# A change to a kernel

A Trainium2 kernel in raw Bass. Each change is traced through the code before it is run; then its result is given, and at the end why.

## The inputs

The reference program's inputs, by name, type and shape:

~~~text
x: float32 [6250, 128]
src: int32 [200000]
dst: int32 [200000]
edge_attr_64: float32 [200000, 64]
L0_gnn_W_e: float32 [64, 128]
L0_gnn_b_e: float32 [128]
L0_gnn_eps: float32 [1]
L0_gnn_W1: float32 [128, 256]
L0_gnn_b1: float32 [256]
L0_gnn_gamma: float32 [256]
L0_gnn_beta: float32 [256]
L0_gnn_W2: float32 [256, 128]
L0_gnn_b2: float32 [128]
L1_gnn_W0: float32 [128, 128]
L1_gnn_b0: float32 [128]
L1_gnn_W1: float32 [128, 128]
L1_gnn_b1: float32 [128]
L1_gnn_W2: float32 [128, 128]
L1_gnn_b2: float32 [128]
~~~

## The kernel

This version passes the check below. Parts that the changes do not touch are left out, as marked.

~~~python
from contextlib import ExitStack
import concourse.bass as bass
from concourse import mybir
F32 = mybir.dt.float32
F32R = mybir.dt.float32r
BF16 = mybir.dt.bfloat16
F16 = mybir.dt.float16
U8 = mybir.dt.uint8
U16 = mybir.dt.uint16
I32 = mybir.dt.int32
ALU = mybir.AluOpType
ACT = mybir.ActivationFunctionType
AX_X = mybir.AxisListType.X
P = 128
J = 8
GE = P * J
W = 72
R = 4
D = 20
DP = D // 4
HP = 4
HQ = HP // 2
ROWP = HP + 2
XB = 5
RB = 24
LB = 4
RE = 2
RING = 5
BEHIND = 2
ENDS = "DAPDADAPDADAP"
TAKEN = 4
SLOTS = 3
ODD = 5
FLAG_STEP = 20
EARLY = 20
PC = 7
CB = 25
BY_DVE = 4
WIDE = 2
TOP12 = -4096
MAGIC = 12582912.0
NIBBLES = 0x0F0F
ONE_BITS = 127 * 2.0 ** 23
FIELD_BITS = 4 * 2.0 ** 23
FREE_COL = 500
DIAG_AT = 16
DIAG = 184
IN_TABLE = "the tables hold offsets of these banks and blocks, made from node numbers below N"
def cdiv(a, b):
    return -(-a // b)
def build(nc, E, x_flat, x_rows, x_cols, src_slots, src_chunks, dst_rows, dst_slots, dst_chunks, edge_cols, we_rows, be_row, par_cols,
          w1_rows, w2_rows, wg_rows, b2_row, out):
    N, F = out.shape
    FE = edge_cols.shape[1] // 2
    H = w1_rows.shape[1]
    NT = cdiv(N, P)
    NP = NT * P
    NL = N - (NT - 1) * P
    KW = cdiv(N, W)
    NA = max(NP, KW * W) + W
    G = cdiv(E, GE)
    GF = E // GE
    REST = E - GF * GE
    LASTJ = cdiv(REST, P)
    G1 = G - P
    CH = G * J
    NCHK = cdiv(E, P)
    HC = NT * DP
    HB = NT * D
    NBLK = cdiv(N, D)
    LOOPS = NBLK * D
    NPR = cdiv(E, 2 * P)
    PIECES = NT // PC
    NCB = cdiv(NBLK, CB)
    LASTC = N - CB * D * (NCB - 1)
    NB = cdiv(N, 512)
    NB4 = cdiv(NT, 4)
# ... lines 78 to 80 left out
    hws = nc.dram_tensor("hws_scratch", (NP, F), F32)
    x1s = nc.dram_tensor("x1_spill", (NP, F), F32)
    degs = nc.dram_tensor("degree_scratch", (NT, P), F32)
    tscr = nc.dram_tensor("table_scratch", (2 * P, 4 * HP), I32)
    adj = nc.dram_tensor("adjacency", (P, NBLK + 8, HB), U8)
    with ExitStack() as ctx:
        def sb(name, shape, dt=F32):
            return ctx.enter_context(nc.sbuf_tensor(name, shape, dt))
        def sem(name):
            return ctx.enter_context(nc.semaphore(name))
        def here():
            return cdiv(nc.sbuf_base, 32) * 32
# ... lines 93 to 132 left out
        bank = sb("bank", [P, 2, 3 * HP + HQ])
# ... lines 134 to 143 left out
        work = sb("work", [P, 7614])
        xn_at = here()
        xn = sb("xn", [P, NT, F])
        dead_end = nc.sbuf_base
        acc_at = here()
        acc = sb("acc", [P, 2, NA])
        z_at = here()
        z = sb("z", [P, 2, NP])
        hT = z[:, 0, :]
        dinv_r = acc[:, 1, 0:NP]
        zf = z[:, :, :].rearrange("p a n -> p (a n)")
        gath = work[:, 0:R * J * F].rearrange("p (r j f) -> p r j f", r=R, j=J)
# ... lines 156 to 181 left out
        taken_low = taken_all.bitcast(U16).rearrange("p s a (n two) -> p s a n two", two=2)[:, :, :, 0:taken_row, 0]
        assert full_at + SLOTS * 2 * HC <= 7614 and taken_at + TAKEN * ODD * (taken_row + 2) <= 10112 and ODD * taken_row == 2 * HC
        wide_at = dead_at
        rowt_at = cdiv(wide_at + WIDE * PC * CB * D * 4, 32) * 32
        halves_at = rowt_at + 2 * 2 * 2048
        halves = nc.alloc_sbuf_tensor_at("halves", [P, 2, NT, F], F32R, offset=halves_at)
        rowt = nc.alloc_sbuf_tensor_at("rowt", [P, 2, 512], F32, offset=rowt_at)
        cut = nc.alloc_sbuf_tensor_at("cut", [P, 2, 512], F32, offset=rowt_at + 4096)
        wide = nc.alloc_sbuf_tensor_at("wide", [P, WIDE, PC, CB * D], F32R, offset=wide_at)
        counts = [nc.alloc_sbuf_tensor_at(f"counts{i}", [P, CB, HB], U8, offset=at)
                  for i, at in enumerate((acc_at, z_at + NP * 4))]
        x1b = z[:, 1, :].rearrange("p (t f) -> p t f", t=NT)
        ends_at = (onehot_at, onehot_at + 4 * F * 4, halves_at + 2 * NT * F * 4)
        last_rows = [nc.alloc_sbuf_tensor_at(f"last_rows{i}", [P, 4, F], F32, offset=at) for i, at in enumerate(ends_at)]
        assert 2 * 4 * F * 4 <= 2 * J * W * 4 and ends_at[2] + 4 * F * 4 <= dead_end
        assert halves_at + NT * F * 4 <= xn_at and halves_at + 2 * NT * F * 4 <= dead_end and CB * HB <= NP * 4
        psE0 = ctx.enter_context(nc.psum_tensor("psE0", [P, J, P], F32))
        psA = ctx.enter_context(nc.psum_tensor("psA", [P, 5, 512], F32))
        psS = ctx.enter_context(nc.psum_tensor("psS", [P, 512], F32))
        psT0 = psA[:, 4, :]
        psE = [psE0, psA[:, 0:2, :].rearrange("p b (a e) -> p (b a) e", e=P)]
        psT = [psT0, psA[:, 2, :]]
        ring = psA[:, :, :].rearrange("p b n -> p (b n)")
        win = psS[:, 0:2 * W].rearrange("p (a w) -> p a w", a=2)
        x_in = sem("x_in")
        idx_in = [sem(f"idx_in{i}") for i in range(2)]
        cols_in = sem("cols_in")
        dst_in = sem("dst_in")
# ... lines 210 to 283 left out
        wide_used2 = sem("wide_used2")
# ... lines 285 to 288 left out
        d_split = sem("d_split")
        d_out = sem("d_out")
        d_h = sem("d_h")
# ... lines 292 to 310 left out
        N_CONST = 9
        N_PAR = 4
        POOLE = [mybir.EngineType.Pool]
        SPE = [mybir.EngineType.SP]
        ACTE = [mybir.EngineType.Activation]
        PEE = [mybir.EngineType.PE]
        DVEE = [mybir.EngineType.DVE]
        STEP_E, STEP_O, STEP_C, STEP_V, STEP_S = range(5)
        def number(engines, ap, low, high):
            return nc.values_load(ap, engines=engines, min_val=low, max_val=high,
                                  skip_runtime_bounds_check_because=IN_TABLE)
        def numbers(engines, ap, low, high):
            return nc.values_load_multi_w_load_instructions(ap, engines=engines, min_val=low, max_val=high,
                                                            skip_runtime_bounds_check_because=IN_TABLE)[1]
        def apart(eng):
            eng.sem_inc(passed, 1)
        def either(eng, engines, k, general_path):
            eng.wait_ge(flag_ok, k + 1)
            general = number(engines, flag_i[0:1, k:k + 1], 0, 1)
            with eng.If(general):
                general_path(eng)
            with eng.Else():
                apart(eng)
        def columns(g):
            return J if g < GF else LASTJ
        def unit(lay, b, c):
            return (lay * NCB + b) * PIECES + c
        def tiles_of(b):
            return [t for t in range(NT) if min((P * t + P - 1) // (CB * D), NCB - 1) == b]
        def alone(q):
            return q < PIECES or WIDE <= q % (NCB * PIECES) < PIECES
        def shares_ve(q):
            return sum(not alone(k) for k in range(q + 1))
        def ready_after(c):
            return min((PC * c + PC - 1) // 4 + 1, NB4 - 1)
        def blocks_in(b):
            return min(CB, NBLK - CB * b)
        def widen(q, b, t0, t1):
            nb = blocks_in(b)
            to = wide[:, q % WIDE, t0:t1, 0:nb * D].rearrange("p a (k d) -> p a k d", d=D // 2)
            c = q % PIECES
            fro = of_sources(b_slot(q), 0, nb, PC * c + t0, PC * c + t1).rearrange("p k (a d) -> p a k d", d=D // 2)
            return to, fro
        def of_sources(slot, k0, k1, t0, t1):
            return counts[slot][:, k0:k1, :].rearrange("p k (h n) -> p (k h) n", h=2)[:, :, t0 * (D // 2):t1 * (D // 2)]
        def b_slot(q):
            return (q // PIECES) % 2
        def store_rows(sp, b):
            tiles = tiles_of(b)
            sp.wait_ge(e_ok, b + 1)
            whole = [t for t in tiles if t < NT - 1]
            sp.dma_start(out[whole[0] * P:(whole[-1] + 1) * P, :].rearrange("(t p) f -> p t f", p=P),
                         last_rows[b % 3][:, 0:len(whole), :]).then_inc(e_out[b % 3], 16)
            if tiles[-1] == NT - 1:
                sp.dma_start(out[(NT - 1) * P:N, :], last_rows[b % 3][0:NL, len(tiles) - 1, :]).then_inc(e_out[b % 3], 16)
        def load_ea(sp, g):
            if g >= RE:
                sp.wait_ge(edge_mm, g - RE + 1)
            sp.dma_start(eaT[:, g % RE, :, :], edge_cols[g, :, :, :]).then_inc(ea_in[g % RE], 16)
# ... lines 370 to 377 left out
        def general_index_loads(sp, sems, with_src):
            sp.dma_start(g_dst, dst_slots[:, :, :]).then_inc(sems["dst"], 16)
            if with_src:
                sp.dma_start(idx[:, :, :], src_slots[:, :, :]).then_inc(sems["idx"], 16)
        def no_edges(ve, done):
            ve.memset(rel[P // 2:P, GF, LASTJ - 1:LASTJ], -1.0).then_inc(done, 1)
            ve.memset(rel[:, GF, LASTJ:J], -1.0).then_inc(done, 1)
        def general_groups(eng, body):
            with eng.Fori(0, GF) as g:
                body(g, P)
            body(GF, P)
        def general_stage(act, sems, at, g, n):
            act.wait_ge(sems["done"], at * KW + g * KW + 1)
            act.activation(g_stage[0:n, :], idx[0:n, bass.ds(g, 1), :].rearrange("p a j -> p (a j)"), ACT.Copy
                           ).then_inc(sems["stage"], 1)
        def general_gather(gp, sems, table, at, g, n, landed):
            gp.wait_ge(sems["stage"], at + g + 1)
            apart(gp)
            for j in range(J):
                gp.indirect_dma_start(g_rows[0:n, j, :], None, table, bass.IndirectOffsetOnAxis(ap=g_stage[0:n, j:j + 1], axis=0)
                                      ).then_inc(landed, 16)
        def edge_columns(pe, slot, n, halves_done=2):
            for half in range(halves_done):
                pe.matmul(psE0[0:n, 4 * half:4 * half + 4, :].rearrange("p j f -> p (j f)"), ones_b[:, 0:n],
                          edge_bias[:, :, :].rearrange("p j f -> p (j f)"), start=True, stop=True)
                for q in range(2 * half, 2 * half + 2):
                    mm = pe.matmul(psE0[0:n, 2 * q:2 * q + 2, :].rearrange("p j f -> p (j f)"), eaT[:, slot, q, 0:n], we[:, :],
                                   start=False, stop=True, skip_group_check=True)
            return mm
        def general_window_mm(pe, sems, at, g, n, degrees):
            with pe.Fori(0, KW) as k:
                pe.wait_ge(sems["hot"], at * KW + g * KW + k + 1)
                pe.wait_ge(sems["done"], at * KW + g * KW + k + 1)
                for j in range(J):
                    mm = pe.matmul(psS[:, 0:W], g_rows[0:n, j, :], onehot[0:n, 0, j, :], start=(j == 0), stop=(j == J - 1))
                if degrees:
                    high = onehot[0:n, 0, :, :].bitcast(BF16).rearrange("p j (w h) -> p j w h", h=2)
                    for j in range(J):
                        mm = pe.matmul(psS[:, W:2 * W], ones_b[0:n, :], high[:, j, :, 1], start=(j == 0), stop=(j == J - 1))
                mm.then_inc(sems["mm"], 1)
# ... lines 418 to 432 left out
        def general_sum_sp(sp):
            general_index_loads(sp, sem_s, False)
            sp.wait_ge(win_added, G)
            sp.dma_start(acc[:, 0, 0:NP], x_cols[:, :]).then_inc(sem_s["cols"], 16)
            def body(g, n):
                sp.wait_ge(sem_s["done"], g * KW + 1)
                part = edge_cols[bass.ds(g, 1), :, :, :].rearrange("a k j p -> k (a j p)")
                sp.dma_start(eaT[:, 0, :, :].rearrange("k j p -> k (j p)"), part).then_inc(sem_s["ea"], 16)
            general_groups(sp, body)
            sp.wait_ge(sem_s["done"], G * KW + 1)
        def general_sum_pool(gp):
            general_groups(gp, lambda g, n: general_gather(gp, sem_s, x_flat[:, :], 0, g, n, sem_s["rows"]))
        def general_sum_act(act):
            def body(g, n):
                general_stage(act, sem_s, 0, g, n)
                act.wait_ge(sem_s["sum"], g + 1)
                act.activation(g_rows[0:n, :, :], g_rows[0:n, :, :], ACT.Relu).then_inc(sem_s["msg"], 1)
            general_groups(act, body)
        def general_sum_pe(pe):
            def body(g, n):
                pe.wait_ge(sem_s["ea"], 16 * g + 16)
                edge_columns(pe, 0, n).then_inc(sem_s["prod"], 1)
                pe.wait_ge(sem_s["msg"], g + 1)
                apart(pe)
                general_window_mm(pe, sem_s, 0, g, n, True)
            general_groups(pe, body)
            pe.wait_ge(sem_s["done"], G * KW + 1)
        def general_sum_ve(ve):
# ... lines 461 to 465 left out
            ve.wait_ge(sem_s["cols"], 16)
            ve.tensor_scalar(acc[:, 0, 0:NP], acc[:, 0, 0:NP], one_eps[:, 0:1], None, ALU.mult).then_inc(sem_s["agg0"], 1)
            ve.wait_ge(sem_s["agg0"], 1)
            ve.wait_ge(sem_s["zero"], 1)
# ... lines 470 to 472 left out
            def body(g, n):
                ve.wait_ge(sem_s["rows"], 16 * J * g + 16 * J)
                ve.wait_ge(sem_s["prod"], g + 1)
                ve.tensor_tensor(g_rows[0:n, :, :], psE0[0:n, :, :], g_rows[0:n, :, :], ALU.add).then_inc(sem_s["sum"], 1)
                ve.wait_ge(sem_s["done"], g * KW + 1)
                general_window_add(ve, sem_s, 0, g, n, True)
            general_groups(ve, body)
            ve.wait_ge(sem_s["done"], G * KW + 1)
        def general_layers_sp(sp):
            general_index_loads(sp, sem_g, True)
            sp.wait_ge(wide_ve, shares_ve(unit(2, NCB - 1, PIECES - 1)))
            sp.wait_ge(wide_act, unit(2, NCB - 1, PIECES))
            sp.dma_start(x1b[:, :, :], x1s[:, :].rearrange("(t p) f -> p t f", p=P)).then_inc(x1_back, 16)
            for lay in range(3):
# ... lines 487 to 501 left out
        def general_layers_pool(gp):
            for lay in range(3):
                gp.wait_ge(sem_g["table"], (lay + 1) * (16 * NB4))
                general_groups(gp, lambda g, n: general_gather(gp, sem_g, hws[:, :], lay * G, g, n, sem_g[f"rows{lay}"]))
            gp.wait_ge(move_ok, 1)
            for b in range(NB4):
                if ENDS[b] == "P":
                    for t in range(4 * b, min(4 * b + 4, NT)):
                        ins = gp.tensor_scalar(x1b[:, t, :], x1b[:, t, :], rstd[:, t:t + 1], shift[:, t:t + 1], ALU.mult, ALU.add)
                    ins.then_inc(fp_ok, 1)
# ... lines 512 to 558 left out
                def body(g, n):
                    pe.wait_ge(sem_g[f"rows{lay}"], 16 * J * g + 16 * J)
                    apart(pe)
                    general_window_mm(pe, sem_g, lay * G, g, n, False)
# ... lines 563 to 633 left out
        def _(sp):
# ... lines 635 to 647 left out
            def store(w, at):
                sp.wait_ge(apart_ok, w + 1)
                if w >= 1:
                    sp.wait_ge(stored[(w - 1) % SLOTS], 16 * ((w - 1) // SLOTS + 1))
                sp.dma_start(adj[:, bass.ds(at, 2), :].rearrange("p a n -> p (a n)"),
                             full[:, w % SLOTS, :, :, :].rearrange("p b h n -> p (b h n)").bitcast(U8)).then_inc(stored[w % SLOTS], 16)
# ... lines 654 to 665 left out
            either(sp, SPE, 0, general_sum_sp)
            sp.dma_start(degs[:, :], acc[0:1, 1, 0:NP].rearrange("o (t p) -> o t p", p=P)).then_inc(deg_out, 16)
            sp.wait_ge(deg_out, 16)
            sp.dma_start(degt[:, :], degs[:, :]).then_inc(deg_in, 16)
            for i in range(SLOTS):
                sp.wait_ge(stored[i], 16 * ((HQ * G + SLOTS - 1 - i) // SLOTS))
            for lay in range(3):
                for b in range(NCB):
# ... lines 674 to 683 left out
                    if q >= 2 * PIECES:
                        sp.wait_ge(wide_ve, shares_ve(q - PIECES - 1))
                        sp.wait_ge(wide_act, q - PIECES)
                    nb = blocks_in(b)
                    sp.dma_start(counts[b_slot(q)][:, 0:nb, :], adj[:, CB * b + 2:CB * b + 2 + nb, :]).then_inc(a_in[b_slot(q)], 16)
                    if lay == 2 and b >= 3:
                        store_rows(sp, b - 3)
# ... lines 691 to 696 left out
        def _(gp):
# ... lines 698 to 727 left out
            gp.wait_ge(x1_out, 16 * NB4)
            gp.wait_ge(d_split, 3 * NB4)
            def load_rows(b):
                tiles = tiles_of(b)
                if b >= 3:
                    gp.wait_ge(e_out[b % 3], 16 * (b // 3))
                gp.dma_start(last_rows[b % 3][:, 0:len(tiles), :],
                             x1s[tiles[0] * P:(tiles[-1] + 1) * P, :].rearrange("(t p) f -> p t f", p=P)).then_inc(e_in[b % 3], 16)
# ... lines 736 to 747 left out
        def _(act):
# ... lines 749 to 754 left out
            act.dma_start(dst_s, dst_slots[:, :, :]).then_inc(slots_in, 16)
            act.dma_start(acc[:, 0, 0:NP], x_cols[:, :]).then_inc(cols_in, 16)
            act.dma_start(w1[:, :], w1_rows[:, :]).then_inc(par_in, 16)
            act.dma_start(w2[:, :, :], w2_rows[:, :, :]).then_inc(par_in, 16)
            act.dma_start(wg[:, :, :], wg_rows[:, :, :]).then_inc(par_in, 16)
            act.dma_start(b2r[:, :], b2_row.partition_broadcast(P)).then_inc(par_in, 16)
            def rectify(g):
                n = columns(g)
                act.wait_ge(sum_ok, g + 1)
                act.activation(gath[:, g % R, 0:n, :], gath[:, g % R, 0:n, :], ACT.Relu).then_inc(msg_ok, 1)
            act.wait_ge(const_ok, N_CONST)
            act.activation(acc[:, 1, :], ones[:, 0:1].to_broadcast([P, NA]), ACT.Copy, scale=0.0).then_inc(deg0_ok, 1)
            act.activation(acc[:, 0, NP:NA], ones[:, 0:1].to_broadcast([P, NA - NP]), ACT.Copy, scale=0.0).then_inc(deg0_ok, 1)
            act.wait_ge(cols_par_in, 16)
            act.activation(one_eps[:, :], par[:, 9:10], ACT.Copy, bias=1.0).then_inc(eps_ok, 1)
            act.wait_ge(eps_ok, 1)
            act.wait_ge(cols_in, 16)
            act.activation(acc[:, 0, 0:NP], acc[:, 0, 0:NP], ACT.Copy, scale=one_eps[:, 0:1]).then_inc(agg0_ok, 1)
            rectify(0)
            def evacuate(w, at):
                act.wait_ge(chunk_mm, w + 1)
                if w >= TAKEN:
                    act.wait_ge(apart_ok, w - TAKEN + 1)
                act.activation(taken[:, w % TAKEN, :, :], ring[:, bass.ds(at, 2 * HC)].rearrange("p (a n) -> p a n", a=ODD), ACT.Copy).then_inc(evac_ok, 1)
            def low_hots(s):
                if s == EARLY:
                    act.wait_ge(lows_in, 2)
                if s >= LB:
                    act.wait_ge(chunk_mm, HQ * (s - LB + 1))
                for q in range(J):
                    ins = act.activation(lows[:, s % LB, q, :], iota_c[:, 0:P], ACT.Abs, bias=low2[:, J * s + q:J * s + q + 1], scale=-1.0)
                ins.then_inc(off_ok, 1)
                act.wait_ge(off_ok, s + 1)
                act.activation(lows[:, s % LB, :, :], lows[:, s % LB, :, :], ACT.Relu, bias=1.0, scale=-1.0).then_inc(low_ok, 1)
# ... lines 789 to 804 left out
            for b in range(NB):
                n = min(512, N - 512 * b)
                act.wait_ge(mlp_mm, b + 1)
                for h in range(2):
                    act.activation(z[:, h, 512 * b:512 * b + n], psE[b % 2][:, 4 * h:4 * h + 4, :].rearrange(
                        "p a e -> p (a e)")[:, 0:n], ACT.Identity, bias=cols[:, h:h + 1]).then_inc(z_ok, 1)
            act.wait_ge(bn_ok, 2)
            for h in range(2):
                act.activation(bn[:, h, 2:3], bn[:, h, 1:2], ACT.Sqrt, bias=tiny[:, 0:1]).then_inc(root_ok, 1)
            def rectified_bn(b):
                n = min(512, N - 512 * b)
                for h in range(2):
                    act.activation(z[:, h, 512 * b:512 * b + n], z[:, h, 512 * b:512 * b + n], ACT.Relu,
                                   bias=bn[:, h, 3:4], scale=bn[:, h, 2:3]).then_inc(y_ok, 1)
            def deviation(b):
                n = min(4, NT - 4 * b)
                act.wait_ge(ln_var, b + 1)
                act.activation(rstd[:, 4 * b:4 * b + n], mv[:, 4 * b:4 * b + n, 1], ACT.Sqrt, bias=tiny[:, 0:1]).then_inc(ln_dev, 1)
            def take_turned(b):
                n = min(4, NT - 4 * b)
                act.wait_ge(t_mm, b + 1)
                act.activation(hT[:, 512 * b:512 * b + P * n], psE[b % 2][:, 0:n, :].rearrange("p a e -> p (a e)"),
                               ACT.Copy).then_inc(t_ok, 1)
            def root_of_degrees(b):
                n = CB * D if b < NCB - 1 else LASTC
                part = dinv_r[:, CB * D * b:CB * D * b + n]
                act.activation(part, part, ACT.Sqrt, bias=1.0).then_inc(dev_r, 1)
            def widen_act(q, b):
                act.wait_ge(looped, q // PIECES + 1)
                if q >= WIDE:
                    if alone(q):
                        act.wait_ge(wide_used, q - WIDE + 1)
                    act.wait_ge(wide_used2, q - WIDE + 1)
                to, fro = widen(q, b, 0 if alone(q) else BY_DVE, PC)
                if q < NCB * PIECES:
                    act.activation(to, fro, ACT.Copy, accum_out=csum[:, 1, q:q + 1]).then_inc(wide_act, 1)
                else:
                    act.activation(to, fro, ACT.Copy).then_inc(wide_act, 1)
            act.wait_ge(bn_ok, 3)
            for b in range(2):
                rectified_bn(b)
            for b in range(NB4 + 4):
# ... lines 847 to 853 left out
                if b >= 4:
                    take_turned(b - 4)
                if b in (5, 9):
                    widen_act(unit(0, 0, (b - 5) // 4), 0)
            def last_deviation(b):
                tiles = tiles_of(b)
                act.wait_ge(e_var, b + 1)
                act.activation(rstd[:, tiles[0]:tiles[-1] + 1], mv[:, tiles[0]:tiles[-1] + 1, 1], ACT.Sqrt, bias=tiny[:, 0:1]
                               ).then_inc(e_dev, 1)
            def high_half(lay, b):
                n = min(4, NT - 4 * b)
                act.wait_ge(d_cut, lay * NB4 + b + 1)
                if b == 0 and lay > 0:
                    act.wait_ge(wide_used2, lay * NCB * PIECES)
                act.activation(halves[:, 0, 4 * b:4 * b + n, :], cut[:, b % 2, 0:P * n].rearrange("p (a e) -> p a e", a=n),
                               ACT.Copy).then_inc(d_high, 1)
            def relu_out(lay, b):
                n = CB * D if b < NCB - 1 else LASTC
                act.wait_ge(d_out, lay * NCB + (b + 1))
                act.activation(hT[:, CB * D * b:CB * D * b + n], rowt[:, b % 2, 0:n], ACT.Relu, bias=bg[:, lay:lay + 1]
                               ).then_inc(d_h, 1)
            for lay in range(3):
                for g in range(NB4):
                    high_half(lay, g)
                    for c in range(PIECES - WIDE):
                        if ready_after(c) == g:
                            widen_act(unit(lay, 0, c + WIDE), 0)
                if lay == 0:
                    root_of_degrees(0)
                for b in range(1, NCB):
                    for c in range(PIECES):
                        widen_act(unit(lay, b, c), b)
                        if lay == 0 and c == min(3, PIECES - 1):
                            root_of_degrees(b)
                        if lay == 2 and b >= 2 and c == 1:
                            last_deviation(b - 2)
                        if c == min(2, PIECES - 1):
                            relu_out(lay, b - 1)
                if lay < 2:
                    for c in range(WIDE):
                        widen_act(unit(lay + 1, 0, c), 0)
                relu_out(lay, NCB - 1)
            last_deviation(NCB - 2)
            last_deviation(NCB - 1)
            act.wait_ge(d_h, 3 * NCB)
            either(act, ACTE, 1, general_layers_act)
        @block.tensor
        def _(pe):
            def edge_product(g):
                pe.wait_ge(ea_in[g % RE], 16 * (g // RE + 1))
                if g >= 1:
                    pe.wait_ge(sum_ok, g)
                edge_columns(pe, g % RE, P, cdiv(columns(g), 4)).then_inc(edge_mm, 1)
# ... lines 907 to 919 left out
            def chunk_pair(p, even_at, odd_at, clear_at):
# ... lines 921 to 923 left out
                w = p // 2
                if p % 2 == 0 and w > BEHIND:
                    pe.wait_ge(evac_ok, w - BEHIND)
                if p % 2 == 0:
                    pe.matmul(ring[:, FREE_COL:][:, bass.ds(clear_at, 1)], lows[:, (p // HP) % LB, 2 * p % J, :], ones_b[:, 0:1],
                              start=True, stop=True)
                for k in (2 * p, 2 * p + 1):
                    for half, at in enumerate((even_at, odd_at)):
                        mm = pe.matmul(ring[:, HC * half:][:, bass.ds(at, HC)], lows[:, (k // J) % LB, k % J, :], hot[:, k % RB, HC * half:HC * half + HC],
                                       start=(k < 1 and half < 1), stop=True, skip_group_check=(k >= 1 or half >= 1))
                if p % 2 == 1:
                    mm.then_inc(chunk_mm, 1)
# ... lines 936 to 959 left out
            for b in range(NB):
# ... lines 961 to 963 left out
                for h in range(2):
                    mm = pe.matmul(psE[b % 2][:, 4 * h:4 * h + 4, :].rearrange("p a e -> p (a e)")[:, 0:n],
                                   w1[:, P * h:P * h + P], acc[:, 0, 512 * b:512 * b + n], start=True, stop=True)
                mm.then_inc(mlp_mm, 1)
            def second_product(b):
                n = min(4, NT - 4 * b)
                pe.wait_ge(y_ok, min(2 * (b + 1), 2 * NB))
                if b >= 2:
                    pe.wait_ge(o_ok, b - 1)
                for t in range(4 * b, 4 * b + n):
                    m = min(P, N - P * t)
                    for h in range(2):
                        mm = pe.matmul(psT[b % 2][0:m, P * (t % 4):P * (t % 4) + P], z[:, h, P * t:P * t + m],
                                       w2[:, h, :], start=(h == 0), stop=(h == 1))
                mm.then_inc(o_mm, 1)
            def turned_rows(b):
                n = min(4, NT - 4 * b)
                pe.wait_ge(x1_ok, b + 1)
                if b >= 2:
                    pe.wait_ge(t_ok, b - 1)
                for t in range(n):
                    mm = pe.transpose(psE[b % 2][:, t, :], xn[:, 4 * b + t, :], ident[:, :])
                mm.then_inc(t_mm, 1)
            def rows_times_weights(lay, b):
                n = min(4, NT - 4 * b)
                if lay > 0:
                    pe.wait_ge(d_h, (lay - 1) * NCB + min((512 * b + P * n - 1) // (CB * D), NCB - 1) + 1)
                if b >= 2:
                    pe.wait_ge(d_taken, lay * NB4 + (b - 1))
                for t in range(n):
                    mm = pe.matmul(psT[b % 2][:, P * t:P * t + P], hT[:, P * (4 * b + t):P * (4 * b + t) + P],
                                   wg[:, lay, :], start=True, stop=True)
                mm.then_inc(d_hw, 1)
            for b in range(NB4 + 3):
# ... lines 998 to 1004 left out
                if b > NB4:
                    pe.wait_ge(t_ok, b - NB4)
                    pe.wait_ge(o_ok, NB4)
                    rows_times_weights(0, b - NB4 - 1)
            pe.wait_ge(t_ok, NB4)
            pe.wait_ge(col_ok, 1)
            def last_turn(b):
                pe.wait_ge(d_h, 2 * NCB + b + 1)
                if b == 0:
                    pe.wait_ge(d_taken, 3 * NB4)
                if b >= 2:
                    pe.wait_ge(e_sum, b - 1)
                for i, t in enumerate(tiles_of(b)):
                    mm = pe.transpose(psT[b % 2][:, P * i:P * i + P], hT[:, P * t:P * t + P], ident[:, :])
                mm.then_inc(e_mm, 1)
            for lay in range(3):
                for b in range(2 if lay == 0 else 0, 3):
                    rows_times_weights(lay, b)
                for b in range(NCB):
                    n = CB * D if b < NCB - 1 else LASTC
                    if b >= 2:
                        pe.wait_ge(d_out, lay * NCB + (b - 1))
                    dest = psE[b % 2][:, 0:4, :].rearrange("p a e -> p (a e)")
                    for c in range(PIECES):
                        if lay == 2 and b == 1 and c == 1:
                            pe.wait_ge(over_ok, 1)
                            pe.matmul(psS[:, 0:1], ones[:, :], flag[:, 2:3], start=True, stop=True)
                            pe.transpose(psA[0:1, 3, 0:P], flag[:, 0:1], ident[:, :]).then_inc(over_mm, 1)
                        if lay == 2 and b >= 1 and c == PIECES - 2:
                            last_turn(b - 1)
                        q = unit(lay, b, c)
                        for a in range(PC):
                            t = PC * c + a
                            if alone(q):
                                if a == 0:
                                    pe.wait_ge(wide_act, q + 1)
                            elif a == 0:
                                pe.wait_ge(wide_ve, shares_ve(q))
                            elif a == BY_DVE:
                                pe.wait_ge(wide_act, q + 1)
                            if b == 0 and t % 4 == 0:
                                if t // 4 + 3 < NB4:
                                    rows_times_weights(lay, t // 4 + 3)
                                pe.wait_ge(d_split, lay * NB4 + (t // 4 + 1))
                                pe.wait_ge(d_high, lay * NB4 + (t // 4 + 1))
                            for half in range(2):
                                mm = pe.matmul(dest[:, 0:n], halves[:, half, t, :], wide[:, q % WIDE, a, 0:n],
                                               start=(t == 0 and half == 0), stop=True,
                                               skip_group_check=not (t == 0 and half == 0))
                            if a == BY_DVE - 1:
                                mm.then_inc(wide_used, 1)
                        mm.then_inc(wide_used2, 1)
            last_turn(NCB - 1)
            pe.wait_ge(e_sum, NCB)
            either(pe, PEE, 1, general_layers_pe)
        @block.vector
        def _(ve):
            steps = [0]
            def link(ins):
                ins.then_inc(step, 1)
                steps[0] += 1
                ve.wait_ge(step, steps[0])
            def table_part(i, c0, c1):
                c = slice(c0, c1)
                if i == 0:
                    link(ve.tensor_scalar(ten_f[:, c], dst_c[:, c], 2.0 / D, 1.0 / D - 0.5, ALU.mult, ALU.add))
                elif i == 1:
                    link(ve.tensor_scalar(ten_f[:, c], ten_f[:, c], MAGIC, None, ALU.add))
                elif i == 2:
                    link(ve.tensor_scalar(ten_c[:, c], ten_f[:, c], -MAGIC, None, ALU.add))
                elif i == 3:
                    link(ve.scalar_tensor_tensor(unit_c[:, c], ten_c[:, c], -D / 2.0, dst_c[:, c], ALU.mult, ALU.add))
                elif i == 4:
                    link(ve.tensor_scalar(spare_c[:, c], unit_c[:, c], 1, 1, ALU.bitwise_and, ALU.logical_shift_left))
                elif i == 5:
                    link(ve.tensor_scalar(scale_i[:, c], ten_c[:, c], 0, 1, ALU.logical_shift_right, ALU.bitwise_and))
                elif i == 6:
                    link(ve.tensor_tensor(spare_c[:, c], spare_c[:, c], scale_i[:, c], ALU.add))
                elif i == 7:
                    link(ve.tensor_scalar(scale_i[:, c], spare_c[:, c], FIELD_BITS, ONE_BITS, ALU.mult, ALU.add))
                elif i == 8:
                    link(ve.tensor_scalar(unit_c[:, c], unit_c[:, c], 1, 0xFFFF, ALU.logical_shift_right, ALU.bitwise_and))
                elif i == 9:
                    link(ve.tensor_scalar(spare_c[:, c], ten_c[:, c], 1, 1, ALU.logical_shift_right, ALU.bitwise_and))
                elif i == 10:
                    link(ve.scalar_tensor_tensor(key[:, c], spare_c[:, c], float(HC), unit_c[:, c], ALU.mult, ALU.add))
                elif i == 11:
                    link(ve.tensor_scalar(raw_hi[:, c], src_c[:, c], 7, 0xFFFF, ALU.logical_shift_right, ALU.bitwise_and))
                elif i == 12:
                    link(ve.scalar_tensor_tensor(key[:, c], raw_hi[:, c], float(DP), key[:, c], ALU.mult, ALU.add))
                elif i == 13 and c1 == CH:
# ... lines 1096 to 1180 left out
            def raise_flag():
                ve.wait_ge(over_mm, 1)
                ve.wait_ge(win_mm, FLAG_STEP + 1)
                link(ve.tensor_reduce(flag[0:1, 3:4], psS[0:1, 2 * P:3 * P], AX_X, ALU.max))
                link(ve.tensor_scalar(flag_i[0:1, 0:1], flag[0:1, 3:4], 0.0, None, ALU.is_gt))
            def add_rows(g):
                n = columns(g)
                ve.wait_ge(rows_in[g % R], 16 * J * (g // R) + 16 * n)
                ve.wait_ge(edge_mm, g + 1)
                ve.tensor_tensor(gath[:, g % R, 0:n, :], psE0[:, 0:n, :], gath[:, g % R, 0:n, :], ALU.add).then_inc(sum_ok, 1)
            def window_hot(g):
                n = P
                if g >= 2:
                    ve.wait_ge(win_mm, g - 1)
                ve.tensor_tensor(onehot[0:n, g % 2, :, :], rel[0:n, g, :].unsqueeze(2).to_broadcast([n, J, W]),
                                 iota_w[0:n, :].unsqueeze(1).to_broadcast([n, J, W]), ALU.is_equal).then_inc(hot_ok, 1)
            def window_held(g):
                n = P
                ve.wait_ge(hot_ok, g + 1)
                ve.tensor_reduce(held[0:n, g % 2, :], onehot[0:n, g % 2, :, :].rearrange("p j w -> p w j"), AX_X, ALU.add
                                 ).then_inc(held_ok, 1)
            def chunk_hot(k):
                if k >= RB:
                    ve.wait_ge(chunk_mm, (k - RB) // 4 + 1)
                ve.tensor_scalar(hot[:, k % RB, :], iota_r[:, :, 0:2 * HC // ODD], key[:, k:k + 1], scale[:, k:k + 1], ALU.is_equal, ALU.mult).then_inc(chunk_ok, 1)
            def take_apart(w):
                ve.wait_ge(evac_ok, w + 1)
                if w >= SLOTS:
                    ve.wait_ge(stored[w % SLOTS], 16 * (w // SLOTS))
                to, fro = full[:, w % SLOTS, :, :, :], taken_low[:, w % TAKEN, :, :]
                ve.tensor_scalar(to[:, :, 0, :], fro, NIBBLES, None, ALU.bitwise_and)
                ve.tensor_scalar(to[:, :, 1, :], fro, 4, NIBBLES, ALU.logical_shift_right, ALU.bitwise_and).then_inc(apart_ok, 1)
            def add_window(g, at):
                ve.wait_ge(win_mm, g + 1)
                ve.tensor_tensor(acc[:, :, bass.ds(at, W)], win, acc[:, :, bass.ds(at, W)], ALU.add).then_inc(win_added, 1)
            def add_last_bias(b):
                n = min(4, NT - 4 * b)
                m = P if b < NB4 - 1 else NL
                if b == 0:
                    ve.wait_ge(x_in, 16)
                    ve.wait_ge(par_in, 16 * N_PAR)
                ve.tensor_tensor(xn[0:m, 4 * b:4 * b + n, :], xn[0:m, 4 * b:4 * b + n, :],
                                 b2r[0:m, :].unsqueeze(1).to_broadcast([m, n, F]), ALU.add).then_inc(bias_ok, 1)
            def base_of(g):
                return number(DVEE, basei[0:1, g:g + 1], 0, N - 1)
# ... lines 1226 to 1296 left out
            def inverse(b):
                n = min(4, NT - 4 * b)
                ve.wait_ge(ln_dev, b + 1)
                ve.reciprocal(rstd[:, 4 * b:4 * b + n], rstd[:, 4 * b:4 * b + n]).then_inc(ln_ok, 1)
                ve.wait_ge(ln_ok, b + 1)
                ve.scalar_tensor_tensor(shift[:, 4 * b:4 * b + n], mv[:, 4 * b:4 * b + n, 0], -1.0, rstd[:, 4 * b:4 * b + n],
                                        ALU.mult, ALU.mult).then_inc(ln_inv, 1)
            def add_self_loops(load):
                b = load % NCB
                ve.wait_ge(a_in[load % 2], 16 * (load // 2 + 1))
                lo = CB * D * b
                hi = lo + blocks_in(b) * D
                for t in range(lo // P, cdiv(hi, P)):
                    k0, k1 = max(lo, P * t) // D, cdiv(min(hi, P * t + P), D)
                    part = of_sources(load % 2, k0 - CB * b, k1 - CB * b, t, t + 1)
                    at = DIAG_AT + D * k0 - P * t
                    ins = ve.tensor_tensor(part, diagonal[:, at:at + D * (k1 - k0)].rearrange("p (k d) -> p k d", d=D // 2), part, ALU.add)
                ins.then_inc(looped, 1)
# ... lines 1315 to 1326 left out
            def inverse_root(b):
                n = CB * D if b < NCB - 1 else LASTC
                part = dinv_r[:, CB * D * b:CB * D * b + n]
                ve.wait_ge(dev_r, b + 1)
                ve.reciprocal(part, part).then_inc(inv_r, 1)
            def widen_ve(q, b):
                ve.wait_ge(looped, q // PIECES + 1)
                if q >= WIDE:
                    ve.wait_ge(wide_used, q - WIDE + 1)
                to, fro = widen(q, b, 0, BY_DVE)
                if q < NCB * PIECES:
                    ve.tensor_scalar(to, fro, 1.0, None, ALU.mult, ALU.add, accum_out=csum[:, 0, q:q + 1]).then_inc(wide_ve, 1)
                else:
                    ve.tensor_copy(to, fro).then_inc(wide_ve, 1)
            def low_half(lay, b):
                n = min(4, NT - 4 * b)
                row = rowt[:, b % 2, 0:P * n]
                ve.wait_ge(d_hw, lay * NB4 + (b + 1))
                if lay > 0 and b == 0:
                    ve.wait_ge(d_h, lay * NCB)
                ve.tensor_tensor(row.rearrange("p (a e) -> p a e", a=n), psT[b % 2][:, 0:P * n].rearrange("p (a e) -> p a e", a=n),
                                 dinv_c[:, 4 * b:4 * b + n].unsqueeze(2).to_broadcast([P, n, F]), ALU.mult
                                 ).then_inc(d_taken, 1)
                ve.wait_ge(d_taken, lay * NB4 + (b + 1))
                if b >= 2:
                    ve.wait_ge(d_high, lay * NB4 + (b - 1))
                ve.tensor_scalar(cut[:, b % 2, 0:P * n].bitcast(I32), row.bitcast(I32), TOP12, None, ALU.bitwise_and
                                 ).then_inc(d_cut, 1)
                ve.wait_ge(d_cut, lay * NB4 + (b + 1))
                if lay == 0 and b == 0:
                    ve.wait_ge(x1_out, 16 * NB4)
                elif b == 0:
                    ve.wait_ge(wide_used2, lay * NCB * PIECES)
                ve.tensor_tensor(halves[:, 1, 4 * b:4 * b + n, :], row.rearrange("p (a e) -> p a e", a=n),
                                 cut[:, b % 2, 0:P * n].rearrange("p (a e) -> p a e", a=n), ALU.subtract
                                 ).then_inc(d_split, 1)
            def last_sums(b):
                tiles = tiles_of(b)
                n = len(tiles)
                ve.wait_ge(e_mm, b + 1)
                ve.wait_ge(e_in[b % 3], 16 * (b // 3 + 1))
                ve.tensor_tensor(last_rows[b % 3][:, 0:n, :], psT[b % 2][:, 0:P * n].rearrange("p (a e) -> p a e", a=n),
                                 last_rows[b % 3][:, 0:n, :], ALU.add).then_inc(e_sum, 1)
                ve.wait_ge(e_sum, b + 1)
                for i, t in enumerate(tiles):
                    ve.bn_stats(stats[:, t, :], last_rows[b % 3][:, i, :]).then_inc(e_stat, 1)
                ve.wait_ge(e_stat, tiles[-1] + 1)
                for t in tiles:
                    ins = ve.bn_aggr(mv[:, t, :], stats[:, t, :])
                ins.then_inc(e_var, 1)
            def last_inverse(b):
                tiles = slice(tiles_of(b)[0], tiles_of(b)[-1] + 1)
                ve.wait_ge(e_dev, b + 1)
                ve.reciprocal(rstd[:, tiles], rstd[:, tiles]).then_inc(e_move, 1)
                ve.wait_ge(e_move, b + 1)
                ve.scalar_tensor_tensor(shift[:, tiles], mv[:, tiles, 0], -1.0, rstd[:, tiles], ALU.mult, ALU.mult).then_inc(e_inv, 1)
            def scale_out(lay, b):
                n = CB * D if b < NCB - 1 else LASTC
                if lay == 0:
                    ve.wait_ge(inv_r, b + 1)
                ve.wait_ge(wide_used2, unit(lay, b, PIECES))
                if b >= 2:
                    ve.wait_ge(d_h, lay * NCB + (b - 1))
                ve.tensor_tensor(rowt[:, b % 2, 0:n], psE[b % 2][:, 0:4, :].rearrange("p a e -> p (a e)")[:, 0:n],
                                 dinv_r[:, CB * D * b:CB * D * b + n], ALU.mult).then_inc(d_out, 1)
            for lay in range(3):
                for g in range(NB4):
                    low_half(lay, g)
                ve.wait_ge(d_split, lay * NB4 + NB4)
                add_self_loops(lay * NCB + 1)
                for b in range(1, NCB):
                    for c in range(PIECES):
                        widen_ve(unit(lay, b, c), b)
                        if lay == 0 and b == 1 and c == 1:
                            inverse_root(0)
                        if lay == 0 and c == min(4, PIECES - 1):
                            inverse_root(b)
                        if c == 1:
                            scale_out(lay, b - 1)
                        if lay == 2 and b >= 2 and c == 2:
                            last_inverse(b - 2)
                        if lay == 2 and b == 1 and c == 3:
                            ve.wait_ge(over_mm, 2)
                            link(ve.tensor_reduce(flag[0:1, 3:4], psA[0:1, 3, 0:P], AX_X, ALU.max))
                            link(ve.tensor_scalar(sums[:, :], psS[0:1, 0:1], float(E + LOOPS), None, ALU.not_equal))
                            link(ve.tensor_tensor(flag[0:1, 3:4], flag[0:1, 3:4], sums[:, 0:1], ALU.add))
                            ve.tensor_scalar(flag_i[0:1, 1:2], flag[0:1, 3:4], 0.0, None, ALU.is_gt).then_inc(flag_ok, 1)
                        if lay == 2 and c == PIECES - 1:
                            last_sums(b - 1)
                        if c == min(5, PIECES - 1) and lay * NCB + b + 1 < 3 * NCB:
                            add_self_loops(lay * NCB + b + 1)
                if lay < 2:
                    for c in range(WIDE):
                        widen_ve(unit(lay + 1, 0, c), 0)
                scale_out(lay, NCB - 1)
                if lay == 0:
                    ve.wait_ge(wide_act, NCB * PIECES)
                    ve.wait_ge(wide_ve, shares_ve(NCB * PIECES - 1))
                    ve.tensor_reduce(flag[:, 2:3], csum[:, :, :].rearrange("p e q -> p (e q)"), AX_X, ALU.add).then_inc(over_ok, 1)
            last_sums(NCB - 1)
            last_inverse(NCB - 2)
            last_inverse(NCB - 1)
            ve.wait_ge(d_h, 3 * NCB)
            either(ve, DVEE, 1, general_layers_ve)
def kernel(**inputs):
# ... lines 1432 to 1441 left out
    src, dst = (np.concatenate([a, np.tile(a[-64:], cdiv(more, 64))[:more]]) for a in (src, dst))
# ... lines 1443 to 1446 left out
    ends = np.concatenate([np.tile(dst[:1], 2 * P), dst, np.tile(dst[-64:], ((2 * P - groups) * GE + 2 * P) // 64)])
# ... lines 1448 to 1450 left out
    laid = dict(x_flat=x, x_rows=x.reshape(tiles, P, f).transpose(1, 0, 2), x_cols=x.T,
# ... lines 1452 to 1458 left out
                par_cols=np.concatenate([weight[k].reshape(-1, P).T for k in ("L0_gnn_b1", "L0_gnn_gamma", "L0_gnn_beta",
                                                                              "L1_gnn_b0", "L1_gnn_b1", "L1_gnn_b2")]
                                        + [np.tile(weight["L0_gnn_eps"], (P, 1))], axis=1),
# ... lines 1462 to 1464 left out
    for name, value in laid.items():
        arrays[f"in_{name}"] = np.ascontiguousarray(value)
        args[name] = nc.dram_tensor(f"in_{name}", arrays[f"in_{name}"].shape,
                                    mybir.dt.from_np(arrays[f"in_{name}"].dtype), kind="ExternalInput").ap()
    out = nc.dram_tensor("out_0", (n, f), F32, kind="ExternalOutput").ap()
# ... lines 1470 to 1473 left out
~~~

## The check

Each version is built for the chip and then run in the instruction-level simulator with its race detector on. The run must end, and the outputs must be finite and agree with the reference within bounds. A version can fail by a data race, a semaphore race, a deadlock, NaN or inf, wrong values, a read of memory that it has not written, or a refusal by the build. The simulator fills memory that was never written with NaN and refuses most reads of bytes that still belong to an earlier tile.

## Change 1, to the kernel above

~~~diff
--- before.py
+++ after.py
@@ -194,7 +194,7 @@
         ends_at = (onehot_at, onehot_at + 4 * F * 4, halves_at + 2 * NT * F * 4)
         last_rows = [nc.alloc_sbuf_tensor_at(f"last_rows{i}", [P, 4, F], F32, offset=at) for i, at in enumerate(ends_at)]
         assert 2 * 4 * F * 4 <= 2 * J * W * 4 and ends_at[2] + 4 * F * 4 <= dead_end
-        assert halves_at + NT * F * 4 <= xn_at and halves_at + 2 * NT * F * 4 <= dead_end and CB * HB <= NP * 4
+        assert NCB % 2 == 1 and PC >= 4 and halves_at + NT * F * 4 <= xn_at and halves_at + 2 * NT * F * 4 <= dead_end and CB * HB <= NP * 4
         psE0 = ctx.enter_context(nc.psum_tensor("psE0", [P, J, P], F32))
         psA = ctx.enter_context(nc.psum_tensor("psA", [P, 5, 512], F32))
         psS = ctx.enter_context(nc.psum_tensor("psS", [P, 512], F32))
@@ -863,8 +863,8 @@
             def high_half(lay, b):
                 n = min(4, NT - 4 * b)
                 act.wait_ge(d_cut, lay * NB4 + b + 1)
-                if b == 0 and lay > 0:
-                    act.wait_ge(wide_used2, lay * NCB * PIECES)
+                if lay > 0 and b < 2:
+                    act.wait_ge(wide_used2, unit(lay - 1, NCB - 1, (4 * b + n - 1) // PC) + 1)
                 act.activation(halves[:, 0, 4 * b:4 * b + n, :], cut[:, b % 2, 0:P * n].rearrange("p (a e) -> p a e", a=n),
                                ACT.Copy).then_inc(d_high, 1)
             def relu_out(lay, b):
@@ -874,7 +874,8 @@
                                ).then_inc(d_h, 1)
             for lay in range(3):
                 for g in range(NB4):
-                    high_half(lay, g)
+                    if lay == 0 or g >= 2:
+                        high_half(lay, g)
                     for c in range(PIECES - WIDE):
                         if ready_after(c) == g:
                             widen_act(unit(lay, 0, c + WIDE), 0)
@@ -889,6 +890,8 @@
                             last_deviation(b - 2)
                         if c == min(2, PIECES - 1):
                             relu_out(lay, b - 1)
+                        if lay < 2 and b == NCB - 1 and c in (5, 6):
+                            high_half(lay + 1, c - 5)
                 if lay < 2:
                     for c in range(WIDE):
                         widen_act(unit(lay + 1, 0, c), 0)
@@ -1018,13 +1021,12 @@
                     mm = pe.transpose(psT[b % 2][:, P * i:P * i + P], hT[:, P * t:P * t + P], ident[:, :])
                 mm.then_inc(e_mm, 1)
             for lay in range(3):
-                for b in range(2 if lay == 0 else 0, 3):
-                    rows_times_weights(lay, b)
+                rows_times_weights(lay, 2)
                 for b in range(NCB):
                     n = CB * D if b < NCB - 1 else LASTC
-                    if b >= 2:
-                        pe.wait_ge(d_out, lay * NCB + (b - 1))
-                    dest = psE[b % 2][:, 0:4, :].rearrange("p a e -> p (a e)")
+                    if lay * NCB + b >= 2:
+                        pe.wait_ge(d_out, lay * NCB + b - 1)
+                    dest = psE[(lay * NCB + b) % 2][:, 0:4, :].rearrange("p a e -> p (a e)")
                     for c in range(PIECES):
                         if lay == 2 and b == 1 and c == 1:
                             pe.wait_ge(over_ok, 1)
@@ -1032,6 +1034,8 @@
                             pe.transpose(psA[0:1, 3, 0:P], flag[:, 0:1], ident[:, :]).then_inc(over_mm, 1)
                         if lay == 2 and b >= 1 and c == PIECES - 2:
                             last_turn(b - 1)
+                        if lay < 2 and b == NCB - 1 and c in (1, 2):
+                            rows_times_weights(lay + 1, c - 1)
                         q = unit(lay, b, c)
                         for a in range(PC):
                             t = PC * c + a
@@ -1342,8 +1346,8 @@
                 n = min(4, NT - 4 * b)
                 row = rowt[:, b % 2, 0:P * n]
                 ve.wait_ge(d_hw, lay * NB4 + (b + 1))
-                if lay > 0 and b == 0:
-                    ve.wait_ge(d_h, lay * NCB)
+                if lay > 0 and b < 3:
+                    ve.wait_ge(d_h, lay * NCB - 2 + b)
                 ve.tensor_tensor(row.rearrange("p (a e) -> p a e", a=n), psT[b % 2][:, 0:P * n].rearrange("p (a e) -> p a e", a=n),
                                  dinv_c[:, 4 * b:4 * b + n].unsqueeze(2).to_broadcast([P, n, F]), ALU.mult
                                  ).then_inc(d_taken, 1)
@@ -1355,8 +1359,8 @@
                 ve.wait_ge(d_cut, lay * NB4 + (b + 1))
                 if lay == 0 and b == 0:
                     ve.wait_ge(x1_out, 16 * NB4)
-                elif b == 0:
-                    ve.wait_ge(wide_used2, lay * NCB * PIECES)
+                elif lay > 0 and b < 2:
+                    ve.wait_ge(wide_used2, unit(lay - 1, NCB - 1, (4 * b + n - 1) // PC) + 1)
                 ve.tensor_tensor(halves[:, 1, 4 * b:4 * b + n, :], row.rearrange("p (a e) -> p a e", a=n),
                                  cut[:, b % 2, 0:P * n].rearrange("p (a e) -> p a e", a=n), ALU.subtract
                                  ).then_inc(d_split, 1)
@@ -1387,10 +1391,12 @@
                 ve.wait_ge(wide_used2, unit(lay, b, PIECES))
                 if b >= 2:
                     ve.wait_ge(d_h, lay * NCB + (b - 1))
-                ve.tensor_tensor(rowt[:, b % 2, 0:n], psE[b % 2][:, 0:4, :].rearrange("p a e -> p (a e)")[:, 0:n],
+                if lay < 2 and b == NCB - 1:
+                    ve.wait_ge(d_split, (lay + 1) * NB4 + 2)
+                ve.tensor_tensor(rowt[:, b % 2, 0:n], psE[(lay * NCB + b) % 2][:, 0:4, :].rearrange("p a e -> p (a e)")[:, 0:n],
                                  dinv_r[:, CB * D * b:CB * D * b + n], ALU.mult).then_inc(d_out, 1)
             for lay in range(3):
-                for g in range(NB4):
+                for g in range(2 if lay > 0 else 0, NB4):
                     low_half(lay, g)
                 ve.wait_ge(d_split, lay * NB4 + NB4)
                 add_self_loops(lay * NCB + 1)
@@ -1413,6 +1419,8 @@
                             ve.tensor_scalar(flag_i[0:1, 1:2], flag[0:1, 3:4], 0.0, None, ALU.is_gt).then_inc(flag_ok, 1)
                         if lay == 2 and c == PIECES - 1:
                             last_sums(b - 1)
+                        if lay < 2 and b == NCB - 1 and c in (4, 5):
+                            low_half(lay + 1, c - 4)
                         if c == min(5, PIECES - 1) and lay * NCB + b + 1 < 3 * NCB:
                             add_self_loops(lay * NCB + b + 1)
                 if lay < 2:
~~~

### Trace

1. The hunks, in order.
   - Assert: adds `NCB % 2 == 1 and PC >= 4`.
   - `high_half`: for layers above 0, b=0 and 1 wait on `wide_used2` of one piece of the last block (`halves[:, 0]`, `cut`).
   - ACT loop: g=0,1 skipped for lay>0; both calls moved into the previous layer's last block at c=5,6.
   - PE: only `rows_times_weights(lay, 2)` before the blocks; `dest` parity and the `d_out` wait become global.
   - PE: rows 0 and 1 of the next layer go before pieces 1 and 2 of the last block (`psT`, `hT`, `d_hw`).
   - `low_half`: `d_h` wait for b<3 (`rowt`); `wide_used2` wait for b<2 (`halves[:, 1]`).
   - `scale_out`: waits `d_split` for the last block; global `psE` parity.
   - DVE loop: g starts at 2 for lay>0; `low_half(lay+1, 0/1)` at c=4,5 of the last block.

2. Sizes. `ENDS` has 13 letters, indexed by b below NB4, so NT is 49 to 52. `PIECES = NT // PC` must cover every tile, which gives NT=49 and PIECES=7. HC=245 and 2*HC=490 lies below FREE_COL 500. N is 6145 to 6272, so NBLK is 308 to 314 and NCB=13. The assert holds, and c=4,5,6 all exist. Each moved call is therefore issued exactly once per layer: (0,1) early, 2..12 in the loop.

3. PSUM `dest`. With s = 13*lay+b, PE writes `psE[s%2]` after `d_out >= s-1`, which is scale_out number s-2. For lay 1 b 0, s=13: psE[1] (first bank of psA), last used by s=11, and the wait is 12, so scale_out(0,11) is done. For s=14 the wait is 13, so scale_out(0,12) is done reading psE0. `scale_out` reads with the same s. While it reads s=12 in psE0, PE fills s=13 in psA's bank 0: different banks. Lay 2, s=26: psE0, last s=24, wait 25. For s=0,1 nothing changed.

4. Does early rows(L+1, 0) overwrite `psT[0]` before its reader? The last reader is low_half(L,12). The function has no `d_taken` wait for b<2. PE, however, passed `d_split >= L*13+13` at t=48 of block 0, and that increment follows the read on DVE, through its own `d_taken` wait. `psT[1]` (low_half(L,11)) is covered too. Rows(L+1,2) rewrites psT[0] after `d_taken >= 13(L+1)+1`, which is low_half(L+1,0). Rows 3 waits for +2. While DVE reads psA bank 4, PE writes bank 2 or the dest bank; no same-bank pair exists.

5. Is `hT` ready for the early rows? b=0 reads columns 0..511 and waits `d_h >= 13L + 511//500 + 1 = 13L+2`, relus 0 and 1. b=1 reads to 1023 and waits 13L+3. ACT may write relu 11 at that time, but that is columns 5500 and up. The last one, b=12, waits for all 13 and is issued at t=36 of block 0; relu_out(L+1,0), the next overwrite, needs d_out of that block, after all its matmuls.

6. `rowt`. low_half(L+1,0) writes rowt[0], last read by relu_out(L,10). With lay=L+1 the wait is 13(L+1)-2 = 13L+11, exactly relus 0..10. b=1: rowt[1], read by relu 11; wait 13L+12. b=2: rowt[0], read by relu 12 after scale_out(L,12); wait 13L+13. scale_out(L,12) itself overwrites rowt[0], which low_half(L+1,0) still uses for its cut and subtraction; the added wait `d_split >= 13(L+1)+2` follows both subtractions. b=3 takes rowt[1], last used by low_half 1 and covered by the same wait.

7. `cut`. The early b=0,1 have no `d_high` wait; the earlier readers on ACT are high_half(L,12) and (L,11). PE waited for `d_high >= 13L+13` at t=48, `wide_used2` follows it, and DVE waited for that in scale_out(L,0). Ordered. For b=2, `d_high >= 13(L+1)+1` requires high_half(L+1,0), which ACT issues at c=5. For b=3 it requires the c=6 one.

8. `halves`. Block 12 of layer L still reads them. b=0 writes tiles 0..3; (4*0+3)//7=0, so the wait is unit(L,12,0)+1: piece 0 (tiles 0..6) finished, and PE increments `wide_used2` once per unit. b=1 writes tiles 4..7; 7//7=1, so piece 1 is finished, covering tile 7. Both ACT and DVE carry it. What about b=2..12, whose wait is gone? DVE issues low_half 2 after scale_out(L,12), which waited `wide_used2 >= unit(L,12,7)`, every piece. ACT's high_half 2 waits `d_cut` from that low_half, so it inherits the order. On layer 0, `x1_out` is still awaited.

9. Deadlock in block 12.
   - PE: rows 0 needs only old relus, then piece 1; rows 1, then piece 2.
   - DVE: c=1 scale_out(11), complete inputs from block 11. At c=4, low_half 0 needs rows 0, relu 10, piece 0. At c=5, low_half 1 needs rows 1, relu 11 and piece 1. Relu 11 is ACT's at c=2, before any new ACT wait, and needs scale_out(11) from DVE c=1.
   - ACT: c=5 high_half 0 needs the cut of DVE c=4; c=6 needs that of DVE c=5. DVE's widen_ve at c=4,5 needs `wide_used` of pieces 2 and 3, which PE reaches with ACT's widens 0..3, already issued. Piece 6 on PE needs both widens of c=6: ACT's comes before its high_half 1, DVE's after low_half 1.
   - In lay 0, inverse_root(12) at DVE c=4 needs ACT's root at c=3. No cycle.

10. Deadlock across the boundary. Next come widens (L+1,0,0) and (0,1), which need pieces 5 and 6 and the `looped` increment from c=5. Then scale_out(L,12), whose `d_split` value is already issued by the same queue, and relu 12. PE at layer L+1: rows 2 needs low_half 0; t=0 rows 3 needs low_half 1; t=0 needs d_split and d_high +1, all early. t=4 needs rows 4, thus low_half 2, which needs relu 12: this follows scale_out(12), whose last input is PE's finished block 12. `ready_after(c)` is 2,4,6,7,9 for c=0..4, so skipping g=0,1 on ACT loses no widen. t=36's rows 9+3=12 need relu 12 only.

11. Counters. `d_hw`, `d_cut`, `d_split`, `d_high`, `d_taken` each still rise from one engine in the order 13L+1, 13L+2, ..., so every threshold names the same event as before. `d_split >= 3*NB4` on the Pool side and `d_taken >= 3*NB4` in `last_turn` stay met only after layer 2. The new calls are guarded with `lay < 2`, so no fourth layer is touched. General paths are left out in part; they start after all `d_h`.

12. Weighing. No fault was found. The riskiest new access is scale_out of the last block rewriting rowt[0] under low_half of the next layer, closed by `ve.wait_ge(d_split, (lay + 1) * NB4 + 2)`; next is the early write into `halves`, closed by the per-piece `wide_used2` waits. The forecast is a pass, with what risk remains lying in the left-out lines.

Verdict before the run: it passes the check (chance of passing: 92 in 100).

### Result

The version passed the check. It also gave the right result on a Trainium2 chip.

## Why change 1 passed

A near version failed with a data race:

~~~text
PsumBankConflict: PSUM bank conflict (core 0): DVE READ(psE0) and the earlier PE WRITE(psE0) both use PSUM bank 0, partitions 0-31, and nothing orders them: the earlier instruction is PE instruction #7980 and engine DVE is only synchronized with PE instructions through #7968.
Prior Instruction I-42733 :  PE Matmult out=[dt.float32@psE0_set:[[1024, 128], [1, 500]]] in=[dt.float32r@wide_52_set+4000:[[7000, 128], [1, 500]], dt.float32r@halves_49_set+6400:[[12544, 128], [1, 128]]] start_tensor_calc=False stop_tensor_calc=True tile_size=(128, 128) tile_position=(0, 0) 
[cut]
~~~

From that version to this one:

~~~diff
--- before.py
+++ after.py
@@ -1025,7 +1025,7 @@
                 for b in range(NCB):
                     n = CB * D if b < NCB - 1 else LASTC
-                    if b >= 2:
-                        pe.wait_ge(d_out, lay * NCB + (b - 1))
-                    dest = psE[b % 2][:, 0:4, :].rearrange("p a e -> p (a e)")
+                    if lay * NCB + b >= 2:
+                        pe.wait_ge(d_out, lay * NCB + b - 1)
+                    dest = psE[(lay * NCB + b) % 2][:, 0:4, :].rearrange("p a e -> p (a e)")
                     for c in range(PIECES):
                         if lay == 2 and b == 1 and c == 1:
@@ -1394,5 +1394,5 @@
                 if lay < 2 and b == NCB - 1:
                     ve.wait_ge(d_split, (lay + 1) * NB4 + 2)
-                ve.tensor_tensor(rowt[:, b % 2, 0:n], psE[b % 2][:, 0:4, :].rearrange("p a e -> p (a e)")[:, 0:n],
+                ve.tensor_tensor(rowt[:, b % 2, 0:n], psE[(lay * NCB + b) % 2][:, 0:4, :].rearrange("p a e -> p (a e)")[:, 0:n],
                                  dinv_r[:, CB * D * b:CB * D * b + n], ALU.mult).then_inc(d_out, 1)
             for lay in range(3):
~~~

The weak place is the accumulator bank at a layer boundary. `NCB` is 13, odd. With `psE[b % 2]`, block 12 of one layer and block 0 of the next both use `psE0`. In the passing kernel before the change, block 0 could not start until `low_half` had waited for `d_h` of all 13 blocks, hence for `scale_out` of block 12. The change moves rows 0 and 1, `low_half` and `high_half` ahead of that `scale_out`, so block 0's first matmuls no longer wait for it.

The near version shows this. The message names a PE write to `psE0` that nothing orders with a DVE read. Its offsets, read as elements, decode so: `halves` 6400 = 6272 + 128 is half 1, tile 1; `wide` 4000 = 3500 + 500 is slot 1, a=1. Slot 1 fits unit(1,0,0) = 91, layer 1 block 0. The read is likely `scale_out(0, 12)`.

Here `psE[(lay * NCB + b) % 2]` puts block 13 in the other tensor, and `pe.wait_ge(d_out, lay * NCB + b - 1)` demands 12, so `scale_out(0, 11)` has left it. The deciding rule, from the message and the Trainium skill's page on PSUM: two engines may not use one bank and quadrant unordered.

The trace in hindsight. Step 3 decided it: s=13 takes psE[1] with wait 12, s=14 takes psE0 with wait 13, s=26 waits 25. All recount correctly.

Step 10 is false in "need relu 12 only": rows 12 also wait for `d_taken` at `lay * NB4` + 11. Step 11 is false in "stay met only after layer 2": `d_split` and `d_taken` reach 39 with `low_half(2, 12)`, before layer 2's blocks finish.

Step 2's lower bound for NT was a guess, since indexing `ENDS` gives only an upper bound of 52; the row 12544 = 2 * 49 * 128 in the message confirms 49. The run settles the doubts on `rowt`, `halves` and deadlock for this shape. Step 11 is also false in "they start after all `d_h`": that holds for the `general_layers` functions, but `either(sp, SPE, 0, general_sum_sp)` stands before the three layers. Step 11 otherwise left the general paths open, as their lines are partly left out.

To carry over. When the head of the next layer is moved ahead of the last evacuation of this one, recheck double-buffer parity across the boundary: with an odd block count, a per-layer `b % 2` and a per-layer `b >= 2` wait reuse the bank still being read.
